# A change to a kernel

A Trainium2 kernel in Tile for eight cores. Each change is traced through the code before it is run; then its result is given, and at the end why.

## The inputs

From the reference program:

~~~python
kernel_name = 'mk_seq_postln_d1_jaxref_r4_19c1e3'
~~~

The reference program's inputs, by name, type and shape, before any split over the cores:

~~~text
L0_attn_x: bfloat16 [4, 1024, 512]
L0_attn_w_qkv: bfloat16 [512, 6144]
L0_attn_w_o: bfloat16 [2048, 512]
L0_ffn_router_w: bfloat16 [32, 512]
L0_ffn_e_bias: bfloat16 [32]
L0_ffn_W_gate: bfloat16 [32, 512, 256]
L0_ffn_W_up: bfloat16 [32, 512, 256]
L0_ffn_W_down: bfloat16 [32, 256, 512]
L0_ffn_shared_gate: bfloat16 [512, 512]
L0_ffn_shared_up: bfloat16 [512, 512]
L0_ffn_shared_down: bfloat16 [512, 512]
~~~

## The kernel

This version passes the check below. Parts that the changes do not touch are left out, as marked.

~~~python
import numpy as np
import ml_dtypes
import concourse.bass as bass
import concourse.tile as tile
from concourse import mybir
_N_CORES = 8
F32 = mybir.dt.float32
BF = mybir.dt.bfloat16
I32 = mybir.dt.int32
U32 = mybir.dt.uint32
ALU = mybir.AluOpType
ACT = mybir.ActivationFunctionType
AX = mybir.AxisListType
GROUPS = [list(range(8))]
ALL8 = ("core_a", "core_b", "hbm")
B, S, D = 4, 1024, 512
NH, DH = 16, 128
E, K, I = 32, 4, 256
CAP = 160
RS_S = 0.703952253
RS_A = 2.38924456
RS_B = 3.0 / RS_S ** 2
RS_C = 0.5 * RS_S ** 3
SCALE_QK = 1.0 / float(np.sqrt(np.float32(DH)))
def input_shard_spec():
    return {
        "L0_ffn_W_gate": (ALL8, None, None),
        "L0_ffn_W_up": (ALL8, None, None),
        "L0_ffn_W_down": (ALL8, None, None),
    }
def _consts():
# ... lines 32 to 44 left out
    c["iota32"] = np.tile(np.arange(32, dtype=np.float32), (128, 1))
# ... lines 46 to 49 left out
    c["iota128"] = np.tile(np.arange(128, dtype=np.float32), (128, 1)).astype(bf)
    c["jrow"] = np.repeat((pj[:, None] == np.arange(4)[None, :]).astype(np.float32), 128, 1).astype(bf)
    c["pidx"] = np.arange(128, dtype=np.float32)[:, None]
    c["cbase"] = np.tile((e // 4 * 128).astype(np.float32), (128, 1))
# ... lines 54 to 70 left out
class _Sched:
    def __init__(self, caps):
        self.caps, self.used = dict(caps), {k: 0 for k in caps}
        self.eng = dict(P=0.0, V=0.0, A=0.0, G=0.0)
        self.now = 0.0
        self.dma = 0.0
        self.slots = [0, 1]
        self.freed = {}
        self.floor = 0.0
        self.slow = 1.0
    def xfer(self, dur):
        self.dma = max(self.dma, self.now + 0.6) + dur
        return self.dma + 0.7
    def get(self, tag, n=1):
        yield lambda: self.used[tag] + n <= self.caps[tag]
        self.used[tag] += n
        times = sorted(self.freed.get(tag, []))
        self.floor = max([self.floor] + times[:n])
        self.freed[tag] = times[n:]
    def get_slot(self):
        yield lambda: bool(self.slots)
        return self.slots.pop()
    def put_slot(self, slot):
        self.slots.append(slot)
    def put(self, tag, n=1):
        self.used[tag] -= n
        self.freed.setdefault(tag, []).extend([self.now] * n)
        assert self.used[tag] >= 0, tag
    def run(self, gens):
        n = len(gens)
        live, end, req = list(range(n)), [self.now] * n, [None] * n
        def step(i, back=None):
            self.now = end[i]
            self.floor = 0.0
            try:
                req[i] = next(gens[i])
            except StopIteration:
                live.remove(i)
            end[i] = max(end[i] if back is None else back, self.floor)
        for i in range(n):
            step(i)
        t = 0.0
        while live:
            best = None
            moved = False
            for i in list(live):
                r = req[i]
                if callable(r):
                    if not r():
                        continue
                    end[i] = max(end[i], t)
                    step(i)
                    moved = True
                    break
                names, dur, gap = r[:3]
                dur *= self.slow if names == "P" else 1.0
                e = min(names, key=lambda k: max(end[i] + gap, self.eng[k]))
                st = max(end[i] + gap, self.eng[e])
                key = max(end[i] + gap, t) if e == "A" else st
                if best is None or key < best[0] - 0.05:
                    best = (key, i, e, dur, st)
            if moved:
                continue
            assert best is not None, f"no step can run: {self.used}"
            key, i, e, dur, st = best
            t = max(t, key)
            back = end[i] if len(req[i]) > 3 else None
            end[i] = self.eng[e] = st + dur
            self.picked = e
            step(i, back)
def _seq(*parts):
    for p in parts:
        if callable(p):
            p = p()
        if p is not None:
            yield from p
def _until(cond):
    while not cond():
        yield cond
def kernel(tc: tile.TileContext, ins: dict, outs: list) -> None:
# ... lines 151 to 160 left out
    x1_dram = nc.dram_tensor("x1_all", [B * S, D], BF)
    y_dram = [nc.dram_tensor(f"y_all{i}", [E * CAP, D], BF) for i in range(3)]
    from contextlib import ExitStack
    with ExitStack() as st:
        cp = st.enter_context(tc.tile_pool(name="const", bufs=1))
        wp = st.enter_context(tc.tile_pool(name="wts", bufs=1))
        big = st.enter_context(tc.tile_pool(name="big", bufs=1))
        sm = st.enter_context(tc.tile_pool(name="small", bufs=2))
        keep = st.enter_context(tc.tile_pool(name="keep", bufs=1))
        psS = st.enter_context(tc.tile_pool(name="psS", bufs=2, space=bass.MemoryType.PSUM))
        psO = st.enter_context(tc.tile_pool(name="psO", bufs=1, space=bass.MemoryType.PSUM))
        psM = st.enter_context(tc.tile_pool(name="psM", bufs=2, space=bass.MemoryType.PSUM))
        def pipeline(slow):
            def cload(name, shape, dt, src=None):
                t = cp.tile(shape, dt, name="c_" + name)
                nc.sync.dma_start(out=t[:], in_=cd[name][:, :] if src is None else src)
                return t
            ident = cload("ident", [128, 128], BF)
            xn0 = big.tile([128, 8, D], BF, name="xn", tag="xn", bufs=2)
# ... lines 180 to 182 left out
            wq_sb = wp.tile([128, 4, 2, 256], BF, name="wq_sb")
# ... lines 184 to 186 left out
            xown = keep.tile([128, B, D], BF, name="xown")
            nc.scalar.dma_start(out=xown[:], in_=x[:, bass.ds(pid_act * 128, 128), :].rearrange("b p d -> p b d"))
            ones1 = cload("ones1", [128, 1], F32)
            wv_sb = big.tile([128, 4, 2048], BF, name="wv_sb", tag="wvx", bufs=1)
# ... lines 191 to 193 left out
            wo_sb = wp.tile([128, 16, D], BF, name="wo_sb")
# ... lines 195 to 197 left out
            rwn = big.tile([32, D], BF, name="rwn", tag="pr", bufs=8)
# ... lines 199 to 201 left out
            ebb = cp.tile([128, 32], BF, name="ebb")
            nc.sync.dma_start(out=ebb[:], in_=eb.rearrange("(o e) -> o e", o=1).broadcast_to([128, 32]))
            mhalf = cp.tile([128, 1], F32, name="mhalf")
# ... lines 205 to 218 left out
            rwT = wp.tile([128, 4, 32], BF, name="rwT")
            def load_router():
                yield from sc.get("pm")
                yield "P", 0.18, 0.0
                ps = psM.tile([128, 4, 32], BF, name="pm")
                for c in range(4):
                    nc.tensor.transpose(ps[:, c, :], rwn[:, c * 128:(c + 1) * 128], ident[:32, :32])
                yield "V", 0.13, 0.2
                nc.vector.tensor_copy(rwT[:], ps[:])
                sc.put("pm")
            def load_T(w, name, dst):
                yield from sc.get("xn")
                n = big.tile([128, 4, 512], BF, name="wnat", tag="xn", bufs=2)
                nc.sync.dma_start(out=n[:], in_=w.rearrange("(c p) d -> p c d", p=128))
                t = wp.tile([128, 4, 512], BF, name=name)
                for dk in range(4):
                    yield from sc.get("pm")
                    yield "P", 0.26, 6.0 if dk == 0 else 0.0
                    p = psM.tile([128, 512], BF, name="pm")
# ... lines 238 to 244 left out
            wd_sb = wp.tile([128, 4, 2, 512], BF, name="wd_sb")
            def load_experts():
                yield from sc.get("wvx")
                wgu = big.tile([128, 2, 4, 4, 256], BF, name="wgu", tag="wvx", bufs=1)
                wg_sb, wu_sb = wgu[:, 0], wgu[:, 1]
                for j in range(4):
                    nc.sync.dma_start(out=wg_sb[:, j], in_=wg[j].rearrange("(c p) i -> p c i", p=128))
                    nc.sync.dma_start(out=wu_sb[:, j], in_=wu[j].rearrange("(c p) i -> p c i", p=128))
                    nc.sync.dma_start(out=wd_sb[:, j], in_=wd[j].rearrange("(c p) d -> p c d", p=128))
                wexp.extend((wg_sb, wu_sb))
            carry = [keep.tile([32, 1], F32, name=f"carry{b}") for b in range(B + 1)]
            nc.vector.memset(carry[0][:], 0.0)
            dtab = keep.tile([128, 128], BF, name="dtab")
            nc.vector.memset(dtab[:], 0.0)
            wts_k, row_k, x1s_k = [], [], []
            xTs = [big.tile([128, 8, 4, 128], BF, name="xT", bufs=2) for b in range(1)]
            def ev():
                return nc.vector.tensor_copy if sc.picked == "V" else nc.scalar.copy
            def transpose_x0():
                xT = xTs[0]
                for n in range(8):
                    yield from sc.get("pm")
                    yield "P", 0.43, 12.0 if n == 0 else 0.0
                    p = psM.tile([128, 512], BF, name="pm")
                    for c in range(4):
                        nc.tensor.transpose(p[:, c * 128:(c + 1) * 128], xn0[:, n, c * 128:(c + 1) * 128], ident[:])
                    yield "VA", 0.33, 0.2
                    ev()(xT[:, n, :, :], p[:].rearrange("p (c t) -> p c t", c=4))
                    sc.put("pm")
            xoT = keep.tile([128, B, 4, 128], BF, name="xoT")
            def transpose_own():
                for b in range(B):
                    yield from sc.get("pm")
                    yield "P", 0.26, 0.0
                    p = psM.tile([128, 512], BF, name="pm")
                    for c in range(4):
                        nc.tensor.transpose(p[:, c * 128:(c + 1) * 128], xown[:, b, c * 128:(c + 1) * 128], ident[:])
                    yield "V", 0.33, 0.2
                    nc.vector.tensor_copy(xoT[:, b, :, :], p[:].rearrange("p (c t) -> p c t", c=4))
                    sc.put("pm")
            def gather_xT(b):
                yield from sc.get("xT")
                yield "G", 0.1, 0.3
                sc.xfer(2.9)
                xT = big.tile([128, 8, 4, 128], BF, name="xT", bufs=2)
                xTs.append(xT)
                with tc.collective(replica_groups=GROUPS, stream="x", shared_outs=[xT[:]], sems=1) as cc:
                    (s,) = cc.sems
                    inc = cc.remote_dma_broadcast_einops(xT[:], xoT[:, b], remote_sem=s, repeat="R p c f -> S p R c f")
                    cc.wait_inc(s, inc, acquire=[xT[:]])
            vT = big.tile([128, B, 2, 8, 128], F32, name="vT", bufs=1)
            def project_v():
                for c16 in range(16):
                    r, h = c16 // 2, c16 % 2
                    yield from sc.get("pm")
                    for c in range(4):
                        if c % 2 == 0:
                            yield "P", 0.53, max(0.0, 29.0 - sc.now) if c16 == 0 else 0.0
                        if c == 0:
                            p = psM.tile([128, 512], F32, name="pm")
                        nc.tensor.matmul(p[:].rearrange("p (b t) -> p b t", b=B), wv_sb[:, c, c16 * 128:(c16 + 1) * 128],
                                         xoT[:, :, c, :], start=(c == 0), stop=(c == 3))
                    yield ("VA", 0.60, 0.2, "on") if c16 < 15 else ("VA", 0.60, 0.2)
                    ev()(vT[:, :, h, r, :], p[:].rearrange("p (b t) -> p b t", b=B))
                    sc.put("pm")
                sc.put("wvx")
                done.add("v")
            qks = {}
            def project(b):
                xT = xTs[b]
                qks[b] = {}
                for h in range(2):
                    for s2 in (1, 0):
                        yield from sc.get("qk")
                        t = qks[b][h, s2] = big.tile([128, S], BF, name="qk", bufs=8)
                        for half in range(2):
                            yield from sc.get("pm")
                            for c in range(4):
                                if c % 2 == 0:
                                    yield "P", 0.53, (2.9 if b and h == 0 and s2 and not half and c == 0 else 0.0)
                                if c == 0:
                                    p = psM.tile([128, 512], F32, name="pm")
                                nc.tensor.matmul(p[:].rearrange("p (r t) -> p r t", r=4),
                                                 wq_sb[:, c, s2, h * 128:(h + 1) * 128],
                                                 xT[:, half * 4:(half + 1) * 4, c, :], start=(c == 0), stop=(c == 3))
                            yield ("VA", 0.60, 0.2, "on") if half == 0 else ("VA", 0.60, 0.2)
                            ev()(t[:, half * 512:(half + 1) * 512], p[:])
                            sc.put("pm")
                    done.add(("qk", b, h))
                sc.put("xT")
            def scores(b, h, qt):
                p = psS.tile([128, S], F32, name="S")
                for half in range(2):
                    nc.tensor.matmul(p[:, half * 512:(half + 1) * 512], qks[b][h, 0][:, qt * 128:(qt + 1) * 128],
                                     qks[b][h, 1][:, half * 512:(half + 1) * 512], start=True, stop=True)
                return p
            accs = []
            bank = psO.tile([128, 512], F32, name="bank")
            def small_ps(slot, p, n):
                o = 128 + 144 * slot
                return bank[:p, o:o + n]
            c4s, rsums = {}, {}
            def attend(b):
                c4 = c4s[b] = big.tile([128, 8, 4], BF, name="c4", bufs=2)
                rs = sm.tile([128, 2, 8], F32, name="rsum")
                rb = sm.tile([128, 2, 8], BF, name="rb")
                prs, cps = {}, {}
                def colsum(h, qt):
                    if qt == 0:
                        cps[h] = bank[:, 64 * h:64 * h + 64].rearrange("p (q k) -> p q k", q=8)
                    for kt in range(8):
                        nc.tensor.matmul(cps[h][:, qt, kt:kt + 1], prs[h, qt][:, kt * 128:(kt + 1) * 128],
                                         rb[:, h, qt:qt + 1], start=True, stop=True)
                    if qt == 7:
                        cs = sm.tile([128, 8], F32, name="cs")
                        nc.vector.reduce_sum(cs[:], cps[h].rearrange("p q k -> p k q"), axis=AX.X)
                        nc.vector.tensor_copy(c4[:, :, h], cs[:])
                        nc.vector.tensor_tensor(c4[:, :, 2 + h], cs[:], c4[:, :, h], op=ALU.subtract)
                def recip(h, qt):
                    with nc.allow_low_precision(reason="the reciprocal row sums are matmul operands"):
                        nc.vector.reciprocal(rb[:, h, qt:qt + 1], rs[:, h, qt:qt + 1])
                steps = [(h, qt) for h in range(2) for qt in range(8)]
                LAG = 3
                for i, (h, qt) in enumerate(steps):
                    if qt == 0:
                        yield from _until(lambda: ("qk", b, h) in done)
                        yield from sc.get("cps") if h == 0 else ()
                    yield "P", 0.70, 0.5
# ... lines 373 to 375 left out
                    pr = prs[h, qt] = big.tile([128, S], BF, name="pr", tag="pr", bufs=8)
                    if slow:
                        m = sm.tile([128, 1], F32, name="slow_m")
                        nc.vector.reduce_max(m[:], p[:], axis=AX.X)
                        nm = sm.tile([128, 1], F32, name="slow_nm")
                        nc.vector.tensor_scalar(nm[:], m[:], -SCALE_QK, None, op0=ALU.mult)
                        nc.scalar.activation(pr[:], p[:], ACT.Exp, bias=nm[:], scale=SCALE_QK, accum_out=rs[:, h, qt:qt + 1])
                    else:
                        nc.scalar.activation(pr[:], p[:], ACT.Exp, scale=SCALE_QK, accum_out=rs[:, h, qt:qt + 1])
                    sc.eng["A"] = max(sc.eng["A"], sc.now) + 1.1
                    if i >= LAG:
                        colsum(*steps[i - LAG])
                    if qt == 7:
                        sc.put("qk", 2)
                for i in range(LAG):
                    yield "P", 0.18, 0.9
# ... lines 392 to 396 left out
            def count_safe(b):
                yield "V", 0.49, 1.5
                rs = rsums[b]
                ok = sm.tile([128, 16], F32, name="ok")
                ok2 = sm.tile([128, 16], F32, name="ok2")
                cnt = sm.tile([128, 1], F32, name="okc")
# ... lines 403 to 406 left out
                acc = keep.tile([128, 4], F32, name=f"okacc{b}")
# ... lines 408 to 412 left out
            def exchange_c(b):
                yield from _until(lambda: b in rsums)
                c4 = c4s[b]
                yield from sc.get("pm")
                yield "P", 0.64, 0.8
                p = psM.tile([4, 8, 128], BF, name="pm")
# ... lines 419 to 421 left out
                cs = sm.tile([4, 8, 128], BF, name="csend", bufs=1)
# ... lines 423 to 426 left out
                crecv = sm.tile([4, 8, 128], BF, name="crecv")
# ... lines 428 to 433 left out
            def exchange_flags():
# ... lines 435 to 438 left out
                fs = sm.tile([4, 8, 8], BF, name="fsend", bufs=1)
# ... lines 440 to 442 left out
                frecv = sm.tile([4, 8, 8], BF, name="frecv", bufs=1)
# ... lines 444 to 448 left out
            def layernorm_stats(t):
                yield "V", 1.00, 0.13
                stt = sm.tile([128, 6], F32, name="bnst", bufs=4)
                nc.vector.bn_stats(stt[:], t)
                mv = sm.tile([128, 2], F32, name="bnmv", bufs=4)
                nc.vector.bn_aggr(mv[:], stt[:])
                ve = sm.tile([128, 1], F32, name="bnve", bufs=4)
                nc.vector.tensor_scalar(ve[:], mv[:, 1:2], 1e-5, None, op0=ALU.add)
                yield "V", 0.27, 0.13
                y = sm.tile([128, 1], F32, name="bny", bufs=4)
                sh = sm.tile([128, 1], I32, name="bnsh", bufs=4)
                nc.vector.tensor_scalar(sh[:], ve[:].bitcast(I32), 1, None, op0=ALU.logical_shift_right)
                nc.vector.tensor_scalar(y[:].bitcast(I32), sh[:], -1.0, float(0x5F1FFFF9), op0=ALU.mult, op1=ALU.add)
                for c in (RS_A, RS_B):
                    yield "V", 0.33, 0.13
                    z = sm.tile([128, 1], F32, name="bnz", bufs=4)
                    nc.vector.scalar_tensor_tensor(z[:], y[:], ve[:], y[:], op0=ALU.mult, op1=ALU.mult)
                    y2 = sm.tile([128, 1], F32, name="bny", bufs=4)
# ... lines 467 to 469 left out
                rs = sm.tile([128, 1], F32, name="bnrs", bufs=4)
                nc.vector.tensor_scalar(rs[:], y[:], RS_C, None, op0=ALU.mult)
                return mv, rs
            def tokens(b):
                yield from _until(lambda: b in crs and "v" in done)
                crecv = crs[b]
                yield from sc.get("pr", 2)
                vc = [big.tile([128, 8, 128], BF, name="vc", tag="pr", bufs=8) for _ in range(2)]
                yield from sc.get("pa")
                pa = psO.tile([128, 512], F32, name="pa")
                for i in range(5):
                    if i < 4:
                        h, half = i // 2, i % 2
                        yield from sc.get("pm")
                        yield "P", 0.37, max(0.0, ct[b] - sc.now) if i == 0 else 0.0
                        p = psM.tile([128, 4, 128], F32, name="pm")
                        nc.tensor.matmul(p[:], hsel[:, h, :], crecv[:, half * 4:(half + 1) * 4, :], start=True, stop=True)
# ... lines 487 to 495 left out
                sc.put("pr", 2)
                yield from _until(lambda: (b == 0 or b - 1 in placed) and (b < 2 or "row" in tks[b - 2]))
                yield "V", 0.60, 0.3
                t = sm.tile([128, D], F32, name="tsum", bufs=1)
# ... lines 500 to 503 left out
                nmr = sm.tile([128, 1], F32, name="x1nmr", bufs=1)
                nc.vector.scalar_tensor_tensor(nmr[:], mv[:, 0:1], -1.0, rs[:], op0=ALU.mult, op1=ALU.mult)
                x1h = sm.tile([128, D], BF, name="x1h")
                nc.scalar.activation(x1h[:], t[:], ACT.Identity, bias=nmr[:], scale=rs[:])
                x1 = keep.tile([128, D], F32, name=f"x1s{b}")
# ... lines 509 to 512 left out
                x1l = sm.tile([128, D], BF, name="x1l", bufs=1)
# ... lines 514 to 516 left out
                p = psM.tile([128, 8, 128], BF, name="pm")
# ... lines 518 to 522 left out
                x1T = keep.tile([128, 4, 128], BF, name=f"x1T{b}")
                nc.vector.tensor_copy(x1T[:], p[:, 0:4, :])
                x1lT = sm.tile([128, 4, 128], BF, name="x1lT", bufs=1)
# ... lines 526 to 533 left out
                ex = sm.tile([128, 32], F32, name="r_ex")
# ... lines 535 to 538 left out
                sc0 = sm.tile([128, 32], F32, name="r_sc0")
                nc.vector.reciprocal(sc0[:], ex[:])
                sx = sm.tile([128, 32], F32, name="r_sc")
                nc.vector.tensor_tensor(sx[:], sc0[:], ebb[:], op=ALU.add)
                v4 = sx[:].rearrange("p (g c) -> p g c", c=4)
                pr6 = sm.tile([128, 8, 6], F32, name="r_p6", bufs=1)
# ... lines 545 to 547 left out
                gs = sm.tile([128, 8], F32, name="r_gs")
                nc.vector.reduce_max(gs[:], pr6[:], axis=AX.X)
                yield "V", 0.95, 0.13
                g8 = sm.tile([128, 8], F32, name="r_g8")
                gi = sm.tile([128, 8], U32, name="r_gi")
                nc.vector.max(g8[:], gs[:])
                nc.vector.max_index(gi[:], g8[:], gs[:])
                g3 = sm.tile([128, 8, 3], F32, name="r_g3", bufs=1)
                nc.vector.tensor_tensor(g3[:], iota32[:, 0:8].unsqueeze(2).broadcast_to([128, 8, 3]),
                                        gi[:, 0:3].unsqueeze(1).broadcast_to([128, 8, 3]), op=ALU.is_equal)
                gm = sm.tile([128, 8], F32, name="r_gm")
                nc.vector.reduce_sum(gm[:], g3[:], axis=AX.X)
                mk = sm.tile([128, 32], F32, name="r_mk")
# ... lines 561 to 563 left out
                m8 = sm.tile([128, 8], F32, name="r_m8")
                mi = sm.tile([128, 8], U32, name="r_mi")
                nc.vector.max(m8[:], mk[:])
                nc.vector.max_index(mi[:], m8[:], mk[:])
                oh = keep.tile([128, 4, 32], BF, name=f"oh{b}")
# ... lines 569 to 576 left out
                cT = sm.tile([32, 128], BF, name="cT")
# ... lines 578 to 584 left out
                ei = keep.tile([128, 4], F32, name=f"ei{b}")
                nc.vector.tensor_copy(ei[:], mi[:, 0:4])
                tk["ei"] = ei
                ow = sm.tile([128, 4, 32], F32, name="r_ow", bufs=1)
                nc.vector.tensor_tensor(ow[:], oh[:], sc0[:].unsqueeze(1).broadcast_to([128, 4, 32]), op=ALU.mult)
                w4 = sm.tile([128, 4], F32, name="r_w4")
                nc.vector.reduce_sum(w4[:], ow[:], axis=AX.X)
                yield "V", 0.73, 0.13
                wsum = sm.tile([128, 1], F32, name="r_ws")
                nc.vector.reduce_sum(wsum[:], w4[:], axis=AX.X)
                nc.vector.tensor_scalar(wsum[:], wsum[:], 1e-20, None, op0=ALU.add)
                wr = sm.tile([128, 1], F32, name="r_wr")
                nc.vector.reciprocal(wr[:], wsum[:])
                wk = keep.tile([128, 4], F32, name=f"wk{b}")
# ... lines 599 to 601 left out
                slot = yield from sc.get_slot()
                yield "P", 0.64, max(0.0, sent + 0.6 - sc.now)
                p = small_ps(slot, 128, 128)
                for r in range(8):
# ... lines 606 to 611 left out
            def shared(b):
                yield from _until(lambda: b in placed and len(shT) == 3)
                tk = tks[b]
                sgT, suT, sdT = shT
                x1T = tk["x1T"]
                yield from sc.get("pr", 1)
                h = big.tile([128, 4, 128], BF, name="sh_h", tag="pr", bufs=8)
                for ik in range(4):
                    yield from sc.get("pm")
                    yield "P", 0.53, 0.0
                    pg = psM.tile([128, 2, 128], F32, name="pm")
                    for c in range(4):
                        nc.tensor.matmul(pg[:, 0, :], sgT[:, c, ik * 128:(ik + 1) * 128], x1T[:, c, :], start=(c == 0), stop=(c == 3))
                    for c in range(4):
                        nc.tensor.matmul(pg[:, 1, :], suT[:, c, ik * 128:(ik + 1) * 128], x1T[:, c, :], start=(c == 0), stop=(c == 3))
                    yield "A", 0.16, 0.2
                    th = sm.tile([128, 128], F32, name="sh_th", bufs=1)
                    nc.scalar.activation(th[:], pg[:, 0, :], ACT.Tanh, scale=0.5)
                    yield "V", 0.53, 0.2
                    tg = sm.tile([128, 128], F32, name="sh_tg", bufs=1)
                    nc.vector.scalar_tensor_tensor(tg[:], th[:], 1.0, pg[:, 0, :], op0=ALU.add, op1=ALU.mult)
                    nc.vector.scalar_tensor_tensor(h[:, ik, :], tg[:], 0.5, pg[:, 1, :], op0=ALU.mult, op1=ALU.mult)
                    sc.put("pm")
                yield from sc.get("pm")
                yield "P", 1.05, 0.2
                pd = psM.tile([128, 512], F32, name="pm")
                for ik in range(4):
                    nc.tensor.matmul(pd[:], h[:, ik, :], sdT[:, ik, :], start=(ik == 0), stop=(ik == 3))
                sc.put("pr", 1)
                yield "V", 0.60, 0.2
                nc.vector.tensor_tensor(tk["x1s"][:], pd[:], tk["x1s"][:], op=ALU.add)
                sc.put("pm")
                done.add(("sh", b))
            def exchange_tok(b, tk):
                call = big.tile([32, 8, 128], BF, name="call", bufs=2)
                with tc.collective(replica_groups=GROUPS, stream="t", shared_outs=[call[:]], sems=1) as cc:
                    (s,) = cc.sems
                    inc = cc.remote_dma_broadcast_einops(call[:], tk["cT"][:], remote_sem=s, repeat="R p f -> S p R f")
                    cc.wait_inc(s, inc, acquire=[call[:]])
                return call
            def exchange_x1(b, tk):
                xv = x1_dram[b * S:(b + 1) * S, :].rearrange("(r p) d -> p r d", p=128)
                with tc.collective(replica_groups=GROUPS, stream="v", shared_outs=[xv], sems=1) as cc:
                    (s,) = cc.sems
                    inc = cc.remote_dma_broadcast_einops(xv, tk["x1h"][:], remote_sem=s, repeat="R p f -> S p R f")
                    cc.wait_inc(s, inc, acquire=[xv])
            def rows(b):
                yield from _until(lambda: b in placed and (b == 0 or "row" in tks[b - 1]))
                tk, call = tks[b], calls[b]
                cnt = call[:, :, 127]
                yield "V", 0.55, 0.13
                tmp = sm.tile([32, 8], F32, name="p_tmp")
                pf = sm.tile([32, 1], F32, name="p_pf")
                tot = sm.tile([32, 1], F32, name="p_tot")
# ... lines 666 to 672 left out
                dg = sm.tile([32, 32], BF, name="p_dg")
                nc.vector.tensor_scalar(dg[:], ident[:32, :32], pf[:], None, op0=ALU.mult)
                compact = b >= 2 and not slow
                if compact:
                    yield "V", 0.27, 0.13
                    st = sm.tile([32, 1], F32, name="p_st", bufs=1)
                    nc.vector.tensor_scalar(st[:], carry[b][:], float(CAP), None, op0=ALU.min)
                    new = sm.tile([32, 1], BF, name="p_new", bufs=1)
# ... lines 681 to 686 left out
                    off = sm.tile([32, 1], F32, name="p_off", bufs=1)
                    nc.vector.tensor_tensor(off[:], pb[:], st[:], op=ALU.subtract)
                    ov = sm.tile([32, 1], F32, name="p_ov", bufs=1)
                    nc.vector.tensor_tensor(ov[:], pb[:], new[:], op=ALU.add)
                    sc.put_slot(slot)
                    ovb = sm.tile([32, 1], BF, name="p_ovb", bufs=1)
                    nc.vector.tensor_scalar(ovb[:], ov[:], 128.5, None, op0=ALU.is_gt)
                    dg2 = sm.tile([32, 32], BF, name="p_dg2", bufs=1)
# ... lines 695 to 697 left out
                    po = small_ps(slot, 1, 1)
                    nc.tensor.matmul(po[:], ovb[:], ones32[:, 0:1], start=True, stop=True)
                    yield "V", 0.06, 0.2
                    tk["over"] = sm.tile([1, 1], F32, name="p_over")
                    nc.vector.tensor_copy(tk["over"][:], po[:])
                    sc.put_slot(slot)
                slot = yield from sc.get_slot()
                yield "P", 0.27, 0.2
                pp = small_ps(slot, 128, 64)
                for k in range(4):
                    nc.tensor.matmul(pp[:, 0:32], upper[:], tk["oh"][:, k, :], start=(k == 0), stop=False)
                nc.tensor.matmul(pp[:, 0:32], ones32[:], dg[:], start=False, stop=True)
                if compact:
                    nc.tensor.matmul(pp[:, 32:64], ones32[:], dg2[:], start=True, stop=True)
                yield "V", 0.53, 0.2
                pm = sm.tile([128, 4, 32], F32, name="p_pm", bufs=1)
                nc.vector.tensor_tensor(pm[:], tk["oh"][:], pp[:, 0:32].unsqueeze(1).broadcast_to([128, 4, 32]), op=ALU.mult)
                p4 = sm.tile([128, 4], F32, name="p_p4")
                nc.vector.reduce_sum(p4[:], pm[:], axis=AX.X)
                yield "V", 1.1 if compact else 0.45, 0.0
                wv = keep.tile([128, 4], F32, name=f"wv{b}")
                nc.vector.scalar_tensor_tensor(wv[:], p4[:], float(CAP), tk["wk"][:], op0=ALU.is_le, op1=ALU.mult)
                rowf = sm.tile([128, 4], F32, name="p_rowf")
                if compact:
                    ob = sm.tile([128, 32], F32, name="p_ob", bufs=1)
                    nc.vector.tensor_tensor(ob[:], pp[:, 32:64], cbase[:], op=ALU.add)
                    nc.vector.tensor_tensor(pm[:], tk["oh"][:], ob[:].unsqueeze(1).broadcast_to([128, 4, 32]), op=ALU.mult)
                    nc.vector.reduce_sum(rowf[:], pm[:], axis=AX.X)
                    nc.vector.tensor_tensor(rowf[:], rowf[:], p4[:], op=ALU.add)
                else:
                    nc.vector.scalar_tensor_tensor(rowf[:], tk["ei"][:], float(CAP), p4[:], op0=ALU.mult, op1=ALU.add)
                sc.put_slot(slot)
                yield "V", 0.47, 0.13
                nc.vector.tensor_scalar(rowf[:], rowf[:], -1.0, float(E * CAP - 1), op0=ALU.add, op1=ALU.min)
                row = keep.tile([128, 4], I32, name=f"row{b}")
                nc.vector.tensor_copy(row[:], rowf[:])
                nc.vector.tensor_scalar(row[:], row[:], 0, E * CAP - 1, op0=ALU.max, op1=ALU.min)
                tk["wv"], tk["row"] = wv, row
            def experts(batches, ydst):
                yield from _until(lambda: batches[-1] in placed and len(wexp) == 2)
                wg_sb, wu_sb = wexp
                lo, hi = 32 * batches[0], 32 * (batches[-1] + 1)
                yield from sc.get("xn", 2)
                yield from sc.get("pr", 1)
                yield from sc.get("pm")
                yield "P", 0.11, 0.2
                pe = psM.tile([128, 1], F32, name="pm")
                nc.tensor.matmul(pe[:hi, :], tri[:hi, :hi], dtab[:hi, 127:128], start=True, stop=True)
                yield "V", 0.49, 0.2
                ex = sm.tile([128, 1], F32, name="e_ex")
                nc.vector.tensor_copy(ex[lo:hi], pe[lo:hi])
                sc.put("pm")
                en = sm.tile([128, 1], F32, name="e_en")
                nc.vector.tensor_tensor(en[lo:hi], ex[lo:hi], dtab[lo:hi, 127:128], op=ALU.add)
                dp = sm.tile([128, 129], BF, name="e_dp")
                nc.vector.tensor_scalar(dp[lo:hi, 0:128], dtab[lo:hi, :], ex[lo:hi], 200.0, op0=ALU.add, op1=ALU.min)
                nc.vector.tensor_copy(dp[lo:hi, 128:129], basec[lo:hi])
                yield "V", 0.30, 0.13
                ge = big.tile([128, 640], BF, name="e_ge", tag="pr", bufs=8)
                nc.vector.tensor_scalar(ge[lo:hi], stab[lo:hi], ex[lo:hi], None, op0=ALU.is_ge)
                yield "V", 0.80, 0.13
                ohs = big.tile([128, 640], BF, name="e_oh", tag="pr", bufs=8)
                nc.vector.scalar_tensor_tensor(ohs[lo:hi], stab[lo:hi], en[lo:hi], ge[lo:hi], op0=ALU.is_lt, op1=ALU.mult)
                idx = sm.tile([128, 5], I32, name="e_idx")
                xg = big.tile([128, 5, D], BF, name="xg", tag="xn", bufs=2)
                for i in range(5):
                    yield from sc.get("pm")
                    yield "P", 0.18, 0.2 if i == 0 else 0.0
                    pg = psM.tile([128, 132], F32, name="pm")
                    nc.tensor.matmul(pg[:, 0:129], ohs[lo:hi, i * 128:(i + 1) * 128], dp[lo:hi, :], start=True, stop=True)
                    yield "V", 0.45, 0.2
                    le = sm.tile([128, 128], F32, name="e_le", bufs=1)
                    ct = sm.tile([128, 1], F32, name="e_ct")
                    nc.vector.tensor_scalar(le[:], pg[:, 0:128], sval[:, i:i + 1], None, op0=ALU.is_le, op1=ALU.add, accum_out=ct[:])
                    nc.vector.tensor_tensor(idx[:, i:i + 1], ct[:], pg[:, 128:129], op=ALU.add)
                    sc.put("pm")
                yield "V", 0.07, 0.13
                sc.put("pr", 1)
                nc.vector.tensor_scalar(idx[:], idx[:], 0, B * S - 1, op0=ALU.max, op1=ALU.min)
                yield "G", 0.7, max(0.2, x1t[batches[-1]] - sc.now)
                gt = [sc.xfer(0.8) + 1.2 for i in range(5)]
                for i in range(5):
                    nc.gpsimd.indirect_dma_start(out=xg[:, i, :], out_offset=None, in_=x1_dram[:, :],
                                                 in_offset=bass.IndirectOffsetOnAxis(ap=idx[:, i:i + 1], axis=0))
                xgT = big.tile([128, 4, 640], BF, name="xgT", tag="xn", bufs=2)
                for i in range(5):
                    yield from sc.get("pm")
                    yield "P", 0.26, max(0.0, gt[i] - sc.now)
                    pt = psM.tile([128, 512], BF, name="pm")
                    for c in range(4):
                        nc.tensor.transpose(pt[:, c * 128:(c + 1) * 128], xg[:, i, c * 128:(c + 1) * 128], ident[:])
                    yield "VA", 0.33, 0.2
                    ev()(xgT[:, :, i * 128:(i + 1) * 128], pt[:].rearrange("p (c t) -> p c t", c=4))
                    sc.put("pm")
                for j in range(4):
                    yield from sc.get("S")
                    yield from sc.get("pr", 1)
                    yield "P", 0.76, 0.2 if j == 0 else 0.0
                    sl = slice(j * CAP, (j + 1) * CAP)
                    p = psS.tile([128, 2, 512], F32, name="S")
                    pG = p[:, 0, 0:2 * CAP].rearrange("p (i s) -> p i s", i=2)
                    pU = p[:, 1, 0:2 * CAP].rearrange("p (i s) -> p i s", i=2)
                    for u, (w, pp) in enumerate(((wg_sb, pG), (wu_sb, pU))):
                        for it in range(2):
                            for c in range(4):
                                nc.tensor.matmul(pp[:, it, :], w[:, j, c, it * 128:(it + 1) * 128], xgT[:, c, sl], start=(c == 0), stop=(c == 3))
                        if u == 0:
                            yield "P", 0.66, 0.0
                    sc.eng["A"] = max(sc.eng["A"], sc.now) + 0.4
                    th = big.tile([128, 2, CAP], F32, name="e_th", tag="pr", bufs=8)
                    nc.scalar.activation(th[:], pG, ACT.Tanh, scale=0.5)
                    yield "V", 0.93, 0.5
                    tg = big.tile([128, 2, CAP], F32, name="e_tg", tag="pr", bufs=8)
                    nc.vector.scalar_tensor_tensor(tg[:], th[:], 1.0, pG, op0=ALU.add, op1=ALU.mult)
                    hh = big.tile([128, 2, CAP], BF, name="e_h", tag="pr", bufs=8)
                    nc.vector.scalar_tensor_tensor(hh[:], tg[:], 0.5, pU, op0=ALU.mult, op1=ALU.mult)
                    sc.put("S")
                    yield from sc.get("qk")
                    ysb = big.tile([80, 2, D], BF, name="ysb", tag="qk", bufs=8)
                    for c in range(2):
                        yield from sc.get("pm")
                        yield "P", 0.53, 0.2
                        py = psM.tile([80, D], F32, name="pm")
                        for it in range(2):
                            nc.tensor.matmul(py[:], hh[:, it, c * 80:(c + 1) * 80], wd_sb[:, j, it, :], start=(it == 0), stop=(it == 1))
                        yield ("VA", 0.55, 0.2, "on") if c == 0 else ("VA", 0.55, 0.2)
                        sc.put("pm")
                        ev()(ysb[:, c, :], py[:])
                    sc.put("pr", 1)
                    yield "G", 0.05, 0.3
                    sc.put("qk")
                    arr = sc.xfer(3.6)
                    yv = ydst[:, :].rearrange("(r j c p) d -> j p r c d", r=8, j=4, p=80)[j]
                    with tc.collective(replica_groups=GROUPS, stream="y", shared_outs=[yv], sems=1) as cc:
                        (s,) = cc.sems
                        inc = cc.remote_dma_broadcast_einops(yv, ysb[:], remote_sem=s, repeat="R p c f -> S p R c f")
                        cc.wait_inc(s, inc, acquire=[yv])
                sc.put("xn", 2)
                ready[id(ydst)] = arr
            def experts_last(b, ydst):
                yield from _until(lambda: b in placed and len(wexp) == 2)
                wg_sb, wu_sb = wexp
                lo, hi = 32 * b, 32 * b + 32
                yield from sc.get("pm")
                yield "P", 0.06, 0.2
                pe = psM.tile([128, 1], F32, name="pm")
                nc.tensor.matmul(pe[:hi, :], tri[:hi, :hi], dtab[:hi, 127:128], start=True, stop=True)
                yield "V", 0.33, 0.2
                en = sm.tile([128, 1], F32, name="e_en")
                nc.vector.tensor_tensor(en[lo:hi], pe[lo:hi], dtab[lo:hi, 127:128], op=ALU.add)
                ex = sm.tile([128, 1], F32, name="e_ex")
                nc.vector.tensor_scalar(ex[lo:hi], pe[lo:hi], float(CAP), None, op0=ALU.min)
                ln = sm.tile([128, 1], BF, name="e_ln", bufs=1)
                nc.vector.scalar_tensor_tensor(ln[lo:hi], en[lo:hi], float(CAP), ex[lo:hi], op0=ALU.min, op1=ALU.subtract)
                sc.put("pm")
                yield from sc.get("pm")
                yield "P", 0.06, 0.2
                pc = psM.tile([128, 1], F32, name="pm")
                nc.tensor.matmul(pc[:], slt[lo:hi, :], ln[lo:hi, :], start=True, stop=True)
                yield "V", 0.75, 0.2
                cs = sm.tile([128, 1], F32, name="e_cs", bufs=1)
                nc.vector.tensor_copy(cs[lo:hi], pc[lo:hi])
                ce = sm.tile([128, 1], F32, name="e_ce", bufs=1)
                nc.vector.tensor_tensor(ce[lo:hi], pc[lo:hi], ln[lo:hi], op=ALU.add)
                ge = sm.tile([128, 128], BF, name="e_ge1", bufs=1)
                nc.vector.tensor_scalar(ge[lo:hi], iota128[lo:hi], cs[lo:hi], None, op0=ALU.is_ge)
                oh = sm.tile([128, 128], BF, name="e_oh1", bufs=1)
                nc.vector.scalar_tensor_tensor(oh[lo:hi], iota128[lo:hi], ce[lo:hi], ge[lo:hi], op0=ALU.is_lt, op1=ALU.mult)
                sc.put("pm")
                yield "V", 0.23, 0.13
                dp = sm.tile([128, 129], BF, name="e_dp")
                nc.vector.tensor_scalar(dp[lo:hi, 0:128], dtab[lo:hi, :], cs[lo:hi], 255.0, op0=ALU.add, op1=ALU.min)
                nc.vector.tensor_copy(dp[lo:hi, 128:129], basec[lo:hi])
                yield from sc.get("pm")
                yield "P", 0.22, 0.2
                pg = psM.tile([128, 132], F32, name="pm")
                nc.tensor.matmul(pg[:, 0:129], oh[lo:hi, :], dp[lo:hi, :], start=True, stop=True)
                yield "V", 0.65, 0.2
                le = sm.tile([128, 128], F32, name="e_le", bufs=1)
                ct = sm.tile([128, 1], F32, name="e_ct")
                nc.vector.tensor_scalar(le[:], pg[:, 0:128], pidx[:], None, op0=ALU.is_le, op1=ALU.add, accum_out=ct[:])
                idx = sm.tile([128, 1], I32, name="e_idx1", bufs=1)
                nc.vector.tensor_tensor(idx[:], ct[:], pg[:, 128:129], op=ALU.add)
                nc.vector.tensor_scalar(idx[:], idx[:], 0, B * S - 1, op0=ALU.max, op1=ALU.min)
                sc.put("pm")
                yield from sc.get("pr", 4)
                yield "G", 0.15, max(0.2, x1t[b] - sc.now)
                gt = sc.xfer(0.4) + 1.2
                xg = big.tile([128, D], BF, name="xg1", tag="pr", bufs=8)
                nc.gpsimd.indirect_dma_start(out=xg[:], out_offset=None, in_=x1_dram[:, :],
                                             in_offset=bass.IndirectOffsetOnAxis(ap=idx[:, 0:1], axis=0))
                yield from sc.get("pm")
                yield "P", 0.43, 0.0
                pk = psM.tile([128, 4, 128], F32, name="pm")
                for j in range(4):
                    nc.tensor.matmul(pk[:, j, :], jrow[lo:hi, j, :], oh[lo:hi, :], start=True, stop=True)
                yield "A", 0.48, 0.2
                sc.put("pm")
                mask = sm.tile([128, 4, 128], BF, name="e_mask", bufs=1)
                nc.scalar.copy(mask[:], pk[:])
                yield from sc.get("pm")
                yield "P", 0.9, max(0.0, gt - sc.now)
                pt = psM.tile([128, 512], BF, name="pm")
                for c in range(4):
                    nc.tensor.transpose(pt[:, c * 128:(c + 1) * 128], xg[:, c * 128:(c + 1) * 128], ident[:])
                yield "V", 0.33, 0.2
                sc.put("pm")
                xgT = big.tile([128, 4, 128], BF, name="xgT1", tag="pr", bufs=8)
                nc.vector.tensor_copy(xgT[:], pt[:].rearrange("p (c t) -> p c t", c=4))
                yield from sc.get("pa")
                py = psO.tile([128, D], F32, name="pa")
                hs, gu = [], {}
                yield from _until(lambda: "att" in done)
                def up(j):
                    yield from sc.get("S")
                    yield "P", 1.06, 0.2 if j == 0 else 0.0
                    p = gu[j] = psS.tile([128, 2, 4, 128], F32, name="S")
                    for u in range(2):
                        w = (wg_sb, wu_sb)[u]
                        for it in range(2):
                            for c in range(4):
                                nc.tensor.matmul(p[:, u, it, :], w[:, j, c, it * 128:(it + 1) * 128], xgT[:, c, :], start=(c == 0), stop=(c == 3))
                    th = gu[j, "th"] = big.tile([128, 2, 128], F32, name="e_th", tag="pr", bufs=8)
                    nc.scalar.activation(th[:], p[:, 0, 0:2, :], ACT.Tanh, scale=0.5)
                    sc.eng["A"] = max(sc.eng["A"], sc.now) + 0.4
                yield from up(0)
                for j in range(4):
                    if j < 3:
                        yield from up(j + 1)
                    yield "V", 1.26, 0.5 if j == 3 else 0.0
                    p = gu[j]
                    tg = big.tile([128, 2, 128], F32, name="e_tg", tag="pr", bufs=8)
                    nc.vector.scalar_tensor_tensor(tg[:], gu[j, "th"][:], 1.0, p[:, 0, 0:2, :], op0=ALU.add, op1=ALU.mult)
                    nc.vector.scalar_tensor_tensor(tg[:], tg[:], 0.5, p[:, 1, 0:2, :], op0=ALU.mult, op1=ALU.mult)
                    hh = big.tile([128, 2, 128], BF, name="e_h", tag="pr", bufs=8)
                    nc.vector.tensor_tensor(hh[:], tg[:], mask[:, j, :].unsqueeze(1).broadcast_to([128, 2, 128]), op=ALU.mult)
                    sc.put("S")
                    yield "P", 0.53, 0.2
                    for it in range(2):
                        nc.tensor.matmul(py[:], hh[:, it, :], wd_sb[:, j, it, :], start=(j == 0 and it == 0), stop=(j == 3 and it == 1))
                sc.put("pr", 4)
                yield "V", 0.60, 0.2
                ysb = sm.tile([128, D], BF, name="ysb1", bufs=1)
                nc.vector.tensor_copy(ysb[:], py[:])
                sc.put("pa")
                yield "G", 0.05, 0.2
                yv = ydst[0:1024, :].rearrange("(r p) d -> p r d", r=8)
                with tc.collective(replica_groups=GROUPS, stream="y", shared_outs=[yv], sems=1) as cc:
                    (s,) = cc.sems
                    inc = cc.remote_dma_broadcast_einops(yv, ysb[:], remote_sem=s, repeat="R p f -> S p R f")
                    cc.wait_inc(s, inc, acquire=[yv])
                ready[id(ydst)] = sc.xfer(2.9)
            def finish(b, ysrc):
                yield from _until(lambda: id(ysrc) in ready and b in tks and "row" in tks[b] and ("qk", 3, 1) in done)
                tk = tks[b]
                yield from sc.get("qk", 4)
                yield from sc.get("pr", 1)
                yield "G", 0.5, max(0.0, ready[id(ysrc)] - sc.now)
                gt = sc.xfer(3.2) + 1.4
                ygs = []
                dw = big.tile([128, 4, 128], BF, name="dw", tag="pr", bufs=8)
                for k in range(4):
                    yg = big.tile([128, D], BF, name="yg", tag="qk", bufs=8)
                    nc.gpsimd.indirect_dma_start(out=yg[:], out_offset=None, in_=ysrc[:, :],
                                                 in_offset=bass.IndirectOffsetOnAxis(ap=tk["row"][:, k:k + 1], axis=0))
                    ygs.append(yg)
                for k in range(4):
                    yield "A", 0.29, 0.0
                    nc.scalar.activation(dw[:, k], ident[:], ACT.Copy, scale=tk["wv"][:, k:k + 1])
                yield from _until(lambda: ("sh", b) in done)
                yield from sc.get("pm")
                yield "P", 0.9, max(0.0, gt - sc.now)
                pa = psM.tile([128, D], F32, name="pm")
                for k in range(4):
                    nc.tensor.matmul(pa[:], dw[:, k], ygs[k][:], start=(k == 0), stop=(k == 3))
                sc.put("qk", 4)
                sc.put("pr", 1)
                yield from sc.get("pr", 2)
                yield "V", 0.60, 0.2
                t2 = big.tile([128, D], F32, name="tsum2", tag="pr", bufs=8)
                nc.vector.tensor_tensor(t2[:], pa[:], tk["x1s"][:], op=ALU.add)
                sc.put("pm")
                mv, rs = yield from layernorm_stats(t2[:])
                yield "V", 0.07, 0.13
                nmr = sm.tile([128, 1], F32, name="ynmr", bufs=2)
                nc.vector.scalar_tensor_tensor(nmr[:], mv[:, 0:1], -1.0, rs[:], op0=ALU.mult, op1=ALU.mult)
                yield "A", 0.71, 0.2
                y = big.tile([128, D], BF, name="yfin", tag="pr", bufs=8)
                nc.scalar.activation(y[:], t2[:], ACT.Identity, bias=nmr[:], scale=rs[:])
                sc.put("pr", 2)
                yield from sc.get("xT")
                yield "G", 0.05, 0.2
                every = big.tile([128, 8, D], BF, name="every", tag="xT", bufs=2)
                with tc.collective(replica_groups=GROUPS, stream="o", shared_outs=[every[:]], sems=1) as cc:
                    (s,) = cc.sems
                    inc = cc.remote_dma_broadcast_einops(every[:], y[:], remote_sem=s, repeat="R p f -> S p R f")
                    cc.wait_inc(s, inc, acquire=[every[:]])
                nc.sync.dma_start(out=out[b].rearrange("(r p) d -> p r d", p=128), in_=every[:])
                sc.xfer(2.9)
                sc.xfer(3.2)
                sc.put("xT")
            tks, crs, calls, shT, wexp, flags, ct, x1t = {}, {}, {}, [], [], [], {}, {}
            placed, ready, done = set(), {}, set()
            sc = _Sched(dict(pm=2, S=1, pr=4, qk=8, xn=2, xT=2, pa=1, cps=1, wvx=1))
            sc.used.update(xn=1, xT=1, wvx=1)
            eng = {mybir.EngineType.PE, mybir.EngineType.Activation, mybir.EngineType.DVE, mybir.EngineType.Pool}
            def new_slots(b, ydst):
                return experts([b], ydst) if slow else experts_last(b, ydst)
            def free(tag):
                sc.put(tag)
            def attend_all():
                for b in range(B):
                    yield from attend(b)
                sc.caps["pr"] = 8
                sc.slow = 1.0
                sc.caps["S"] = 2
                done.add("att")
            def chain(b):
                return _seq(exchange_c(b), tokens(b))
            def full_experts():
                return _seq(_until(lambda: 0 in rsums), load_T(sg, "sgT", shT), load_T(su, "suT", shT), load_T(sd, "sdT", shT), experts([0, 1], y_dram[0]))
            def safe():
                for b in range(B):
                    yield from _until(lambda: b in rsums)
                    yield from count_safe(b)
                yield from _until(lambda: 3 in placed)
                yield from exchange_flags()
            with tc.manual_schedule(engines=eng):
                ys = [y_dram[0], y_dram[0], y_dram[1], y_dram[2]]
                sc.run([
                    chain(0), chain(1), chain(2), chain(3), new_slots(3, y_dram[2]), rows(0), rows(1), full_experts(), attend_all(),
                    rows(3), finish(3, ys[3]),
                    _seq(transpose_x0(), lambda: free("xn"), project(0), transpose_own(), gather_xT(1), gather_xT(2), load_router(),
                         lambda: project(1), gather_xT(3), project_v(), load_experts(), lambda: project(2), lambda: project(3)),
                    new_slots(2, y_dram[1]), rows(2),
                    _seq(*[shared(b) for b in range(B)]), finish(0, ys[0]), finish(1, ys[1]), finish(2, ys[2]), safe(),
                ])
                frecv = flags[0]
                fl = sm.tile([1, 1], F32, name="fl")
                nc.vector.reduce_sum(fl[:], frecv[0:1, :, 0], axis=AX.X)
                for b in range(2, B):
                    if "over" in tks[b]:
                        nc.vector.tensor_tensor(fl[:], fl[:], tks[b]["over"][:], op=ALU.add)
                flag = sm.tile([1, 1], I32, name="flag")
                nc.vector.tensor_copy(flag[:], fl[:])
            return flag
        flag = pipeline(False)
        unsafe = nc.values_load(flag[0:1, 0:1], min_val=0, max_val=128)
        with tc.If(unsafe > 0):
            pipeline(True)
~~~

## The check

Each version is built for the chip and then run in the instruction-level simulator with its race detector on. The run must end, and the outputs must be finite and agree with the reference within bounds. A version can fail by a data race, a semaphore race, a deadlock, NaN or inf, wrong values, a read of memory that it has not written, or a refusal by the build. The simulator fills memory that was never written with NaN and refuses most reads of bytes that still belong to an earlier tile. Tile gives a tile its slot at its first write; tiles of one tag take their slots in the order in which the code first writes them, while other ready work may be reordered; a deadlock over slots is found when the kernel is built.

## Change 1, to the kernel above

~~~diff
--- before.py
+++ after.py
@@ -896,7 +896,7 @@
                 mask = sm.tile([128, 4, 128], BF, name="e_mask", bufs=1)
                 nc.scalar.copy(mask[:], pk[:])
                 yield from sc.get("pm")
-                yield "P", 0.9, max(0.0, gt - sc.now)
+                yield "P", 0.43, max(0.0, gt - sc.now)
                 pt = psM.tile([128, 512], BF, name="pm")
                 for c in range(4):
                     nc.tensor.transpose(pt[:, c * 128:(c + 1) * 128], xg[:, c * 128:(c + 1) * 128], ident[:])
@@ -1028,7 +1028,8 @@
                     chain(0), chain(1), chain(2), chain(3), new_slots(3, y_dram[2]), rows(0), rows(1), full_experts(), attend_all(),
                     rows(3), finish(3, ys[3]),
                     _seq(transpose_x0(), lambda: free("xn"), project(0), transpose_own(), gather_xT(1), gather_xT(2), load_router(),
-                         lambda: project(1), gather_xT(3), project_v(), load_experts(), lambda: project(2), lambda: project(3)),
+                         lambda: project(1), gather_xT(3), lambda: project(2), lambda: project(3)),
+                    _seq(_until(lambda: ("qk", 0, 1) in done), project_v(), load_experts()),
                     new_slots(2, y_dram[1]), rows(2),
                     _seq(*[shared(b) for b in range(B)]), finish(0, ys[0]), finish(1, ys[1]), finish(2, ys[2]), safe(),
                 ])
~~~

### Trace

1. The diff, in order.
 - Hunk 1, `experts_last`: the modelled duration before the `pt` transposes goes from 0.9 to 0.43. Touches only the emission order; tag `pm`, `xg1`, `ident` are unchanged.
 - Hunk 2a: `project_v(), load_experts()` leave the projection sequence. Touches `xoT`, `wv_sb`, `vT`, tags `pm`, `wvx`.
 - Hunk 2b: a new generator, index 12, waits for `("qk", 0, 1) in done`, then runs the two.

2. Hunk 1. Can a duration alter what is read? `yield "P", 0.43, max(0.0, gt - sc.now)` only feeds `end[i]` and `eng[e]`. `xg` is written by the indirect DMA in the same generator, above the transposes, and Tile orders that pair. This closes in itself.

3. Does the move disturb `wvx`? `project_v` ends with `sc.put("wvx")`, and `load_experts` begins with `yield from sc.get("wvx")`. `sc.used.update(... wvx=1)` holds the tag until then. `wv_sb` is therefore read by all 64 matmuls in the trace before `wgu` is first written. `experts` still waits for `len(wexp) == 2`. Closed.

4. What wrote `xoT` before `project_v` read it? The read is `xoT[:, :, c, :]` with `c = 0`: all four `b`. The only writes are `nc.vector.tensor_copy(xoT[:, b, :, :], ...)` in `transpose_own`, for `b = 0..3`. Formerly both stood in one `_seq`, so the order was fixed. Now `project_v` waits only for `("qk", 0, 1)`, which `project(0)` adds before `transpose_own` starts. Nothing in the new wait names `xoT`. The remaining question is whether the 29.0 delay saves it.

5. Times for generator 11. `transpose_x0`: first P at 12.0; each trip costs 0.43 + 0.2 + 0.33 = 0.96; eight trips end at 19.68. `project(0)`: each (h, s2) costs 1.06, then 1.06 (the first eviction is "on", so it does not advance the generator), then 0.2 + 0.6, in all 2.92. Four of them give 11.68, so `("qk", 0, 1)` appears no earlier than 31.36, and attention's P steps only push it later. By then `max(0.0, 29.0 - sc.now)` is 0. The constant gives no delay.

6. The choice at that point. Generator 11 takes one `pm` and requests P for 0.26. Generator 12 sees its condition true, `end[12] = max(end[12], t)`, where `t` is about the start of the last eviction (about 30.76 in the uncontended case). `sc.get("pm")` finds 1 + 1 <= 2. The freed list has been holding one entry between steps of this serial chain, which generator 11 took, so generator 12 gets no later floor. It requests P with gap 0. If P is free before about 31.3, generator 12 has the smaller key and its matmuls `c = 0, 1` are traced before any write of `xoT`.

7. If P is busy instead, the tie goes to index 11, which emits only `b = 0`'s transposes; it must then spend 0.2 + 0.33 on V before `b = 1`. Generator 12 is ready at P's next free moment. Can attention occupy every opening through three more trips? Its step asks `"P", 0.70, 0.5`; that gap after its own P end leaves P open, and generator 12, already ready, has the smaller key there. Lines 373 to 375 are left out, but they sit after this yield and do not remove the gap. Generator 12 therefore goes before `b = 1..3` are written.

8. Could Tile restore the order? Dependencies come from access history in trace order. A matmul traced before the copy has no earlier writer to wait on; the later copy becomes write-after-read. `manual_schedule` has P in its engine set, so the matmul stays where it was emitted. `xoT` is a single tile of `keep`, so the bytes for `b = 1..3`, possibly all four, have no writer yet at that read.

9. Other places. `gather_xT` remains behind `transpose_own` in generator 11, so its read of `xoT` is sound. `tokens` still waits for `"v" in done`. Two `pm` users at a time fit `pm=2`, and neither holder needs a second slot to finish.

10. Weighing. Slot use and `wvx` hold. The first `project_v` matmul takes an `xoT` operand not yet written, on either tie outcome. The expected first symptom is an unwritten read; NaN in `vT` would be the consequence if the read itself were let through.

Verdict before the run: it reads memory that it has not written, or goes out of bounds (chance of passing: 4 in 100).

### Result

The version read memory that it had not written, or went out of bounds.

~~~text
concourse.bass_interp.WorkerFailure: Worker process crashed during simulation: 1 (exit code 1), 2 (exit code 1), 3 (exit code 1), 4 (exit code 1), 5 (exit code 1), 6 (exit code 1), 7 (exit code 1), 8 (exit code 1)
Worker 1 raised RuntimeError: Attempt to read data for sbuf tensor xoT_191 (id: 41) accessed memory that's uninitialized
(The other workers' errors are in this exception's `raised`, and on stderr.)
~~~

## Trying a fix

Step 4 found it: `xoT_191`, reported uninitialized by worker 1, is read by `project_v`, whose new wait names no `xoT` write. The repair waits for batch `B - 1`'s copy. The move also dropped `"v"`'s implied ordering after `load_router`; `tokens` likely reads `rwT`, so it gets that wait.

~~~diff
--- before.py
+++ after.py
@@ -226,4 +226,5 @@
                 yield "V", 0.13, 0.2
                 nc.vector.tensor_copy(rwT[:], ps[:])
+                done.add("rwT")
                 sc.put("pm")
             def load_T(w, name, dst):
@@ -282,4 +283,5 @@
                     yield "V", 0.33, 0.2
                     nc.vector.tensor_copy(xoT[:, b, :, :], p[:].rearrange("p (c t) -> p c t", c=4))
+                    done.add(("xo", b))
                     sc.put("pm")
             def gather_xT(b):
@@ -472,5 +474,5 @@
                 return mv, rs
             def tokens(b):
-                yield from _until(lambda: b in crs and "v" in done)
+                yield from _until(lambda: b in crs and "v" in done and "rwT" in done)
                 crecv = crs[b]
                 yield from sc.get("pr", 2)
@@ -1030,5 +1032,5 @@
                     _seq(transpose_x0(), lambda: free("xn"), project(0), transpose_own(), gather_xT(1), gather_xT(2), load_router(),
                          lambda: project(1), gather_xT(3), lambda: project(2), lambda: project(3)),
-                    _seq(_until(lambda: ("qk", 0, 1) in done), project_v(), load_experts()),
+                    _seq(_until(lambda: ("xo", B - 1) in done), project_v(), load_experts()),
                     new_slots(2, y_dram[1]), rows(2),
                     _seq(*[shared(b) for b in range(B)]), finish(0, ys[0]), finish(1, ys[1]), finish(2, ys[2]), safe(),
~~~

`("xo", B - 1)` is added only after all four copies are traced, and `transpose_own` follows `project(0)`, so the old condition still holds. Neither `transpose_own` nor `load_router` waits on `project_v` or `tokens`, so the two waits form no cycle, and no tag count changes. What remains is a fault hidden by the crash: the new interleaving of `pm` users or `pr` slots, or an order in a left-out line. That weighs modestly. Chance of passing: 85 in 100.

The patched version passed the check.

The run confirms that the two waits together suffice in the simulator; the patched version was not run on a chip. The wait on the last `xoT` copy is the one that removes the reported read. It cures the fault. It gives up starts of `project_v` before the four copies and any start of `tokens` before the `rwT` copy, and `project_v` may still interleave with `project(1)` to `project(3)`. The `"rwT"` wait rests on a guess at left-out lines of `tokens`, and no run tested it alone, so its need is unproven.

## Why change 1 failed

The decisive rule comes from the code: `_Sched.run` sets the trace order by its modelled times, and across generators a data order is certain only where a condition that one waits on supplies it. Before the change, one `_seq` held `transpose_own()` ahead of `project_v()`, and that position alone protected the read.

A chip would be harmed (not run): the matmul is emitted ahead of the copy, so it would use old SBUF bytes and `vT` would be wrong.

The trace in hindsight. Step 4 decided it, and steps 6 to 8 carry it to the read.

Step 5 is false in "it does not advance the generator" and in "in all 2.92": `sc.get("pm")` takes the single freed time as `floor`, so each half costs 1.06 + 0.2 + 0.6 = 1.86. Each (h, s2) is 3.72, four are 14.88, and the flag appears at 34.56 uncontended, not 31.36.

Step 6 inherits this: "about 30.76" should be 33.96, and "31.3" about 34.5. The finding stands, since 29.0 is passed either way.

Step 7 touches left-out lines in `attend`. Step 9 checks that `tokens` still waits for `"v"`, but not that `"v"` formerly implied a finished `load_router`; the patched version adds that order. The results do not settle which tie outcome occurred.

To carry over. When a stage moves from a sequential generator into its own, check that every writer of every buffer it reads, here `xoT`, is certain to be traced before its new waits can end, and do not count on a modelled delay to supply the order. Check also what the stage's own flag used to imply for those that wait on it.
